# A change to a kernel

A Trainium2 kernel in raw Bass. Each change is traced through the code before it is run; then its result is given, and at the end why.

## The inputs

From the reference program:

~~~python
kernel_name = 'mk_conv_preact_d1_conv_nchw512_a931c7'
_drawn_inputs = setup_inputs
def setup_inputs(seed: int = 0):
    np.random.seed(seed)
    _w = jnp.asarray
    def _rec_inputs():
        import jax
        import jax.numpy as jnp
        _gk = jax.random.key(seed)
        x = -7.109e-05 + 0.9999 * jax.random.normal(jax.random.fold_in(_gk, 1), (8, 512, 128, 128), jnp.float32)
        return x
    x = _rec_inputs()
    def _L0_conv_setup():
        import jax, jax.numpy as jnp
        import numpy as np
        GROUPS = 32
        C = 512
        CG = C // GROUPS
        B, H, W = (8, 128, 128)
        EPS = 1e-05
        def _gn(x, w, b):
            m = jnp.mean(x, axis=(2, 3), keepdims=True)
            v = jnp.mean((x - m) ** 2, axis=(2, 3), keepdims=True)
            xn = (x - m) * jax.lax.rsqrt(v + EPS)
            return xn * w[None, :, None, None] + b[None, :, None, None]
        def _conv1x1(x, w, b):
            return jnp.einsum('nchw,oc->nohw', x, w) + b[None, :, None, None]
        key = jax.random.key(seed)
        ks = jax.random.split(key, 12)
        s = lambda k, shape: jax.random.normal(k, shape, dtype=jnp.float32) * 0.05
        return {'x': jax.random.normal(ks[0], (B, C, H, W), dtype=jnp.float32), 'w_cc': s(ks[1], (CG, 2 * CG)), 'b_cc': s(ks[2], (CG,)), 'gn1_w': jnp.ones((CG,), jnp.float32), 'gn1_b': jnp.zeros((CG,), jnp.float32), 'w_s1': s(ks[3], (CG, CG)), 'b_s1': s(ks[4], (CG,)), 'w_ph': s(ks[5], (CG, CG)), 'b_ph': s(ks[6], (CG,)), 'w_pw': s(ks[7], (CG, CG)), 'b_pw': s(ks[8], (CG,)), 'w_s3': s(ks[9], (CG, CG, 3, 3)), 'b_s3': s(ks[10], (CG,)), 'gn2_w': jnp.ones((CG,), jnp.float32), 'gn2_b': jnp.zeros((CG,), jnp.float32)}
    _L0_conv_all = _L0_conv_setup()
    _L0_conv_in = {k: v for k, v in _L0_conv_all.items() if k in ('w_cc', 'b_cc', 'gn1_w', 'gn1_b', 'w_s1', 'b_s1', 'w_ph', 'b_ph', 'w_pw', 'b_pw', 'w_s3', 'b_s3', 'gn2_w', 'gn2_b', )}
    del _L0_conv_all
    return {
        "x": x,
        "L0_conv_w_cc": _L0_conv_in["w_cc"],
        "L0_conv_b_cc": _L0_conv_in["b_cc"],
        "L0_conv_gn1_w": _L0_conv_in["gn1_w"],
        "L0_conv_gn1_b": _L0_conv_in["gn1_b"],
        "L0_conv_w_s1": _L0_conv_in["w_s1"],
        "L0_conv_b_s1": _L0_conv_in["b_s1"],
        "L0_conv_w_ph": _L0_conv_in["w_ph"],
        "L0_conv_b_ph": _L0_conv_in["b_ph"],
        "L0_conv_w_pw": _L0_conv_in["w_pw"],
        "L0_conv_b_pw": _L0_conv_in["b_pw"],
        "L0_conv_w_s3": _L0_conv_in["w_s3"],
        "L0_conv_b_s3": _L0_conv_in["b_s3"],
        "L0_conv_gn2_w": _L0_conv_in["gn2_w"],
        "L0_conv_gn2_b": _L0_conv_in["gn2_b"],
    }
def setup_inputs(seed=0):
    import zlib
    import numpy as np
    out = dict(_drawn_inputs(seed))
    spreads = {'L0_conv_gn1_w': (1.0, 0.2),
     'L0_conv_gn1_b': (0.0, 0.8),
     'L0_conv_gn2_w': (1.0, 0.6),
     'L0_conv_gn2_b': (0.0, 0.8)}
    factors = {'L0_conv_w_s1': 22.983,
     'L0_conv_b_s1': 8.0,
     'L0_conv_w_ph': 8.0,
     'L0_conv_b_ph': 8.0,
     'L0_conv_w_pw': 8.0,
     'L0_conv_b_pw': 8.0,
     'L0_conv_b_s3': 64.0}
    for name, (base, spread) in spreads.items():
        noise = np.random.default_rng([zlib.crc32(name.encode()), seed]).standard_normal(out[name].shape)
        drawn = base * np.exp(spread * noise) if base else spread * noise
        out[name] = jnp.asarray(drawn.astype(out[name].dtype))
    for name, factor in factors.items():
        out[name] = (out[name] * factor).astype(out[name].dtype)
    return out
~~~

## The kernel

This version passes the check below. Parts that the changes do not touch are left out, as marked.

~~~python
from contextlib import ExitStack
import concourse.bass as bass
from concourse import mybir
F32 = mybir.dt.float32
BF16 = mybir.dt.bfloat16
ALU = mybir.AluOpType
ACT = mybir.ActivationFunctionType
AX_X = mybir.AxisListType.X
P = 128
N, C, HT, W = 8, 512, 128, 128
CG = 16
RB = P // CG
NB = HT // RB
GROUPS = N * C // CG
PIX = HT * W
WP = W + 2
UNITS = GROUPS // 2
XS = 4
EPS = 1e-5
KW = 3
HALO = 2 * CG * KW
HALF = 2
BB = 4
RUN = (NB - 2) * WP + W
W_LOADS = 6
PER = 4
def conv_attention(nc, x, by_channel, wconv, same_channel, row_masks, halo_mask, out):
    x_g = x.rearrange("n (g c) (b r) w -> (n g) r c b w", c=CG, r=RB)
    out_g = out.rearrange("n (g c) (b r) w -> (n g) r c b w", c=CG, r=RB)
    with ExitStack() as ctx:
        def sb(name, shape, dt=F32):
            return ctx.enter_context(nc.sbuf_tensor(name, shape, dt))
        def psum(name, shape):
            return ctx.enter_context(nc.psum_tensor(name, shape, F32))
        def sem(name):
            return ctx.enter_context(nc.semaphore(name))
        xt = sb("xt", [P, XS, 2, NB, W])
        gated = sb("gated", [P, 2, 2, NB, WP])
        halo = sb("halo", [HALO, 2, 2, NB * WP])
        sp_buf = sb("sp_buf", [P, 4, NB, W])
        junk = sb("junk", [P, 3, NB * W], BF16)
        weights = sb("weights", [P, by_channel.shape[1]])
        whalo_in = sb("whalo_in", [HALO, CG])
        masks = sb("masks", [P, 3, RB])
        hmask = sb("hmask", [HALO, RB])
        mask_pix = sb("mask_pix", [P, RB])
        W_conv = sb("W_conv", [P, KW, P])
        w_part = sb("w_part", [P, 2, KW, P])
        W_halo = sb("W_halo", [HALO, P])
        W_s1h = sb("W_s1h", [P, P])
        W_s1w = sb("W_s1w", [P, P])
        W_rows = sb("W_rows", [P, P])
# ... lines 53 to 59 left out
        M_chan = sb("M_chan", [P, P])
        S_chan = sb("S_chan", [P, P])
        sums = sb("sums", [P, 2, 2, NB])
# ... lines 63 to 73 left out
        negm = sb("negm", [P, 4, 2])
# ... lines 75 to 81 left out
        cgate = sb("cgate", [P, 2, 2])
        kfac = sb("kfac", [P, 4, 2])
        consts = sb("consts", [P, 8])
        ssum2 = sb("ssum2", [P, 4, 2])
        share2 = sb("share2", [P, 4, 2])
        negm2 = sb("negm2", [P, 4])
        ssq2 = sb("ssq2", [P, 4])
        var2_e = sb("var2_e", [P, 4])
        rstd2 = sb("rstd2", [P, 4])
        scale2 = sb("scale2", [P, 4])
        bias2 = sb("bias2", [P, 4])
        conv_ps = psum("conv_ps", [P, 2, HALF * BB, W])
        norm_ps = psum("norm_ps", [P, 512])
        pos_ps = psum("pos_ps", [P, 512])
        gn2_ps = psum("gn2_ps", [P, 512])
        cw_ps = psum("cw_ps", [P, 512])
        w_in = sem("w_in")
        w_dve = sem("w_dve")
        w_pe = sem("w_pe")
        w_pool = sem("w_pool")
        x_in = [[sem(f"x_in{s}{j}") for j in range(2)] for s in range(XS)]
        halo_in = [[sem(f"halo_in{s}{j}") for j in range(2)] for s in range(2)]
        stored = [sem(f"stored{s}") for s in range(4)]
        sums_done = sem("sums_done")
        tot_done = sem("tot_done")
# ... lines 107 to 120 left out
        mod_done = sem("mod_done")
        conv_mm = sem("conv_mm")
        evac = sem("evac")
        mean2_mm = sem("mean2_mm")
        maxima_mm = sem("maxima_mm")
        negm2_done = sem("negm2_done")
        sq2_done = sem("sq2_done")
# ... lines 128 to 138 left out
        cgn = sem("cgn")
        cgate_done = sem("cgate_done")
        kfac_done = sem("kfac_done")
        def later(n, first):
            return not isinstance(n, int) or n >= first
        def real(u):
            return not isinstance(u, int) or 0 <= u < UNITS
        def turns(eng, body):
            first, last = 1, (UNITS - 4) // PER
            for t in range(-3, first * PER):
                body(t, t % PER)
            with eng.Fori(first, last) as turn:
                for q in range(PER):
                    body(turn * PER + q, q)
            for t in range(last * PER, UNITS + 1):
                body(t, t % PER)
# ... lines 155 to 160 left out
        wconv_rep = wconv_rep.rearrange("p (kw kh o) -> p kw kh o", kw=KW, kh=3)
        V = {n: vec[:, i:i + 1] for i, n in enumerate(_VECS)}
        MAXIMA = slice(2, 2 + 2 * RB)
        VAR2 = slice(2, 3)
        block = ctx.enter_context(nc.Block())
        @block.sync
        def _(sp):
            sp.dma_start(weights[:].rearrange("p k -> p () k"), by_channel.rearrange("c k -> c () k").to_broadcast(
                [CG, RB, by_channel.shape[1]])).then_inc(w_in, 16)
            hv = wconv.rearrange("c (kw kh o) -> (c kw) kh o", kw=KW, kh=3)
            sp.dma_start(whalo_in[0:HALO // 2, :], hv[:, 0, :]).then_inc(w_in, 16)
            sp.dma_start(whalo_in[HALO // 2:HALO, :], hv[:, 2, :]).then_inc(w_in, 16)
            sp.dma_start(S_chan[:, :], same_channel).then_inc(w_in, 16)
            sp.dma_start(masks[:], row_masks).then_inc(w_in, 16)
            sp.dma_start(hmask[:, :], halo_mask).then_inc(w_in, 16)
            def body(t, q):
                u, s = t - 1, (q - 1) % XS
                v, vs = t + 3, (q + 3) % XS
                h, hs = t + 1, (q + 1) % 2
                def group(rows, n):
                    size = CG * PIX
                    at = n * size if isinstance(n, int) else sp.snap(n * size)
                    first = rows[0, 0]
                    return [bass.AP(tensor=first.tensor, offset=at + r * W, ap=[list(d) for d in first.ap])
                            for r in range(RB)]
                def load(j):
                    if real(v):
                        come = group(x_g, 2 * v + j)
                        if later(v, XS):
                            sp.wait_ge(final, 2 * (v - XS) + j + 1)
                        for r in range(RB):
                            sp.dma_start(xt[r:P:RB, vs, j], come[r]).then_inc(x_in[vs][j], 16)
                def store(j):
                    if real(u):
                        g = 2 * (s % 2) + j
                        to = group(out_g, 2 * u + j)
                        sp.wait_ge(final, 2 * u + j + 1)
                        for r in range(RB):
                            sp.dma_start(to[r], sp_buf[r:P:RB, g]).then_inc(stored[g], 16)
                def halo_rows(j):
                    if real(h):
                        flat = gated[:, hs, j].rearrange("p b w -> p (b w)")
                        sp.wait_ge(mod_done, 2 * h + j + 1)
                        for side in range(2):
                            row = RB - 1 if side == 0 else 0
                            src = flat[row:P:RB, 0:NB * WP]
                            at = 0 if side == 0 else WP
                            shifts = bass.AP(tensor=src.tensor, offset=src.offset + at,
                                             ap=[list(src.ap[0]), [1, KW], [1, RUN]])
                            to = WP if side == 0 else 0
                            sp.dma_start(halo[side * CG * KW:(side + 1) * CG * KW, hs, j, to:to + RUN],
                                         shifts).then_inc(halo_in[hs][j], 16)
                load(0)
                store(0)
                halo_rows(0)
                halo_rows(1)
                load(1)
                store(1)
            turns(sp, body)
            for g in range(4):
                sp.wait_ge(stored[g], 16 * RB * (GROUPS // 4))
        @block.gpsimd
        def _(pool):
            nc.gpsimd.memset(M_all[:, :], 1.0 / (CG * PIX)).then_inc(w_pool, 1)
            for i, value in enumerate((-0.5, 1.0 / (NB * W), 1.0, EPS)):
                nc.gpsimd.memset(consts[:, 2 * i:2 * i + 2], value).then_inc(w_pool, 1)
            nc.gpsimd.memset(halo[:], 0.0).then_inc(w_pool, 1)
            pool.wait_ge(w_pool, 6)
            pool.wait_ge(w_in, 16 * W_LOADS)
            def rstd2_power(u, s, j):
                g = 2 * (s % 2) + j
# ... lines 232 to 269 left out
            def gate_products(u, s, j):
                d = s % 2
                if j == 0:
                    pool.wait_ge(ghr_done, u + 1)
                    pool.wait_ge(gates_done, 4 * u + 4)
                    if later(u, 2):
                        pool.wait_ge(conv_mm, 4 * (u - 2) + 4)
                nc.gpsimd.tensor_tensor(gated[:, d, j, :, 1:1 + W],
                                        gate_w[:, d, j].unsqueeze(1).to_broadcast([P, NB, W]),
                                        gate_hr[:, d, j].unsqueeze(2).to_broadcast([P, NB, W]),
                                        ALU.mult).then_inc(gp_done, 1)
# ... lines 281 to 307 left out
        @block.scalar
        def _(act):
            act.wait_ge(w_in, 16 * W_LOADS)
            act.wait_ge(w_pool, 6)
            def evacuate(u, s, h):
                j, k = h // 2, h % 2
                g = 2 * (s % 2) + j
                act.wait_ge(conv_mm, 4 * u + h + 1)
                if k == 0:
                    if later(u, 2):
                        act.wait_ge(stored[g], 8 * RB * (u - s % 2))
                nc.scalar.activation(sp_buf[:, g, k * 8:k * 8 + 8], conv_ps[:, h % 2], ACT.Identity,
                                     bias=V["b_s3"], accum_out=ssum2[:, g, k:k + 1]).then_inc(evac, 1)
            def square2(u, s, j):
                g = 2 * (s % 2) + j
                n = 2 * u + j
                if j == 0:
                    act.wait_ge(mean2_mm, 2 * u + 1)
                else:
                    act.wait_ge(mean2_mm, 2 * u + 2)
                if later(n, 4):
                    act.wait_ge(sig2, n - 3)
                nc.scalar.activation(share2[:, g], gn2_ps[:, 0:2], ACT.Copy, scale=-1.0,
                                     accum_out=negm2[:, g:g + 1]).then_inc(negm2_done, 1)
                act.wait_ge(negm2_done, n + 1)
                act.wait_ge(evac, 2 * n + 2)
                if later(n, 1):
                    act.wait_ge(sq2_done, n)
                nc.scalar.activation(junk[:, 2], sp_buf[:, g].rearrange("p b w -> p (b w)"), ACT.Square,
                                     bias=negm2[:, g:g + 1], accum_out=ssq2[:, g:g + 1]).then_inc(sq2_done, 1)
            def variance2(u, s, j):
                g = 2 * (s % 2) + j
                n = 2 * u + j
                act.wait_ge(var2_mm, n + 1)
                if later(n, 4):
                    act.wait_ge(rstd2_done, n - 3)
                nc.scalar.activation(var2_e[:, g:g + 1], gn2_ps[:, VAR2], ACT.Identity,
                                     bias=consts[:, 6:7]).then_inc(var2_done, 1)
            def spatial_gate(u, s, j):
                g = 2 * (s % 2) + j
                n = 2 * u + j
                act.wait_ge(rstd2_done, n + 1)
                if later(n, 4):
                    act.wait_ge(sig2, n - 3)
                nc.scalar.activation(scale2[:, g:g + 1], rstd2[:, g:g + 1], ACT.Copy,
                                     scale=V["gn2_w"]).then_inc(aff2, 1)
                act.wait_ge(aff2, 2 * n + 1)
                nc.scalar.activation(bias2[:, g:g + 1], negm2[:, g:g + 1], ACT.Identity,
                                     scale=scale2[:, g:g + 1], bias=V["gn2_b"]).then_inc(aff2, 1)
                act.wait_ge(aff2, 2 * n + 2)
                act.wait_ge(sq2_done, n + 1)
                flat = sp_buf[:, g].rearrange("p b w -> p (b w)")
                nc.scalar.activation(flat, flat, ACT.Sigmoid, scale=scale2[:, g:g + 1],
                                     bias=bias2[:, g:g + 1]).then_inc(sig2, 1)
            def body(t, q):
                a, sa = t + 1, (q + 1) % XS
                da = sa % 2
                b, sb_ = t - 1, (q - 1) % XS
                if real(b):
                    evacuate(b, sb_, 3)
                if real(a):
                    act.wait_ge(mean_mm, a + 1)
                    if later(a, 4):
# ... lines 371 to 377 left out
                        nc.scalar.activation(junk[:, j], xt[:, sa, j].rearrange("p b w -> p (b w)"), ACT.Square,
                                             bias=negm[:, sa, j:j + 1],
                                             accum_out=ssq[:, da, j:j + 1]).then_inc(sq_done, 1)
                if real(b):
                    square2(b, sb_, 1)
                if real(t):
                    evacuate(t, q, 0)
                if real(a):
                    pos = pos_ps[:, 0:2 * (NB + W)].rearrange("p (j n) -> p j n", j=2)
                    act.wait_ge(pos_mm, a + 1)
# ... lines 388 to 393 left out
                    for j in range(2):
                        nc.scalar.activation(gate_w[:, da, j], pos[:, j, NB:NB + W], ACT.Sigmoid,
                                             scale=rstd[:, sa, j:j + 1], bias=b_pos[:, 1:2]).then_inc(gates_done, 1)
                if real(b):
                    variance2(b, sb_, 1)
                if real(t):
                    evacuate(t, q, 1)
                if real(b):
                    spatial_gate(b, sb_, 1)
                if real(t):
                    square2(t, q, 0)
                if real(t):
                    evacuate(t, q, 2)
                    variance2(t, q, 0)
                    spatial_gate(t, q, 0)
                if real(a):
                    act.wait_ge(cgn, 9 * a + 9)
                    if later(a, 2):
                        act.wait_ge(kfac_done, a - 1)
# ... lines 413 to 415 left out
        def _(dve):
            made = [0]
            def link(ins):
                made[0] += 1
                ins.then_inc(w_dve, 1)
                dve.wait_ge(w_dve, made[0])
            dve.wait_ge(w_in, 16 * W_LOADS)
            def expand(dst, rep, mask, parts=P):
                link(nc.vector.tensor_tensor(dst.rearrange("p (o r) -> p o r", r=RB),
                                             rep.unsqueeze(2).to_broadcast([parts, CG, RB]),
                                             mask.unsqueeze(1).to_broadcast([parts, CG, RB]), ALU.mult))
            for kw in range(KW):
                expand(W_conv[:, kw], wconv_rep[:, kw, 1], masks[:, 1])
                for i, kh in enumerate((0, 2)):
                    expand(w_part[:, i, kw], wconv_rep[:, kw, kh], masks[:, kh])
                    link(nc.vector.tensor_tensor(W_conv[:, kw], W_conv[:, kw], w_part[:, i, kw], ALU.add))
            expand(W_halo[:, :], whalo_in[:, :], hmask[:, :], HALO)
            expand(W_s1h[:, :], ws1_rep[:, :], masks[:, 1])
            expand(W_ph[:, :], wph_rep[:, :], masks[:, 1])
            expand(W_pw[:, :], wpw_rep[:, :], masks[:, 1])
            expand(W_gmp[:, :], wcc_rep[:, 1], masks[:, 1])
            for dst, rep in ((W_s1w, ws1_rep[:, :]), (W_gap, wcc_rep[:, 0])):
                link(nc.vector.tensor_scalar(dst[:, :].rearrange("p (o r) -> p o r", r=RB),
                                             rep.unsqueeze(2).to_broadcast([P, CG, RB]), 1.0 / RB, None, ALU.mult))
            link(nc.vector.tensor_scalar(M_chan[:, :], S_chan[:, :], 1.0 / PIX, None, ALU.mult))
            link(nc.vector.tensor_scalar(mask_pix[:, :], masks[:, 1], float(PIX), None, ALU.mult))
            dve.wait_ge(w_pe, 1)
            link(nc.vector.tensor_copy(W_rows_m[:, :], pos_ps[:, 0:P]))
            link(nc.vector.tensor_copy(W_cols_m[:, :], pos_ps[:, P:2 * P]))
            link(nc.vector.tensor_scalar(W_rows[:, :], pos_ps[:, 0:P], 1.0 / W, None, ALU.mult))
            link(nc.vector.tensor_scalar(W_cols[:, :], pos_ps[:, P:2 * P], 1.0 / NB, None, ALU.mult))
            link(nc.vector.tensor_tensor(b_pos[:, :], pos_ps[:, 2 * P:2 * P + 2], vec[:, 4:6], ALU.add))
            for s in range(2):
                for col in (0, WP - 1):
                    link(nc.vector.memset(gated[:, s, :, :, col:col + 1], 0.0))
            def finish(u, s, j):
                g = 2 * (s % 2) + j
                n = 2 * u + j
# ... lines 454 to 460 left out
            def body(t, q):
# ... lines 462 to 487 left out
                def modulate(j):
                    if real(a):
                        dve.wait_ge(gp_done, 2 * a + j + 1)
                        nc.vector.scalar_tensor_tensor(gated[:, da, j, :, 1:1 + W], xt[:, sa, j],
                                                       negm[:, sa, j:j + 1], gated[:, da, j, :, 1:1 + W],
                                                       ALU.add, ALU.mult).then_inc(mod_done, 1)
                row_sums(0)
                if real(a):
# ... lines 496 to 540 left out
            turns(dve, body)
        @block.tensor
        def _(pe):
            pe.wait_ge(w_dve, 24)
            nc.tensor.matmul(pos_ps[:, 0:P], W_s1h[:, :], W_ph[:, :], start=True, stop=True)
            nc.tensor.matmul(pos_ps[:, P:2 * P], W_s1w[:, :], W_pw[:, :], start=True, stop=True)
            nc.tensor.matmul(pos_ps[:, 2 * P:2 * P + 1], W_ph[:, :], V["b_s1"], start=True, stop=True)
            nc.tensor.matmul(pos_ps[:, 2 * P + 1:2 * P + 2], W_pw[:, :], V["b_s1"], start=True,
                             stop=True).then_inc(w_pe, 1)
            pe.wait_ge(w_dve, 29)
            pe.wait_ge(w_pool, 6)
            pos = pos_ps[:, 0:2 * (NB + W)].rearrange("p (j n) -> p j n", j=2)
            def mm(ps, lhsT, rhs, start=True, stop=True):
                return nc.tensor.matmul(ps, lhsT, rhs, start=start, stop=stop)
            def body(t, q):
# ... lines 556 to 558 left out
                def mean():
                    if real(a):
                        pe.wait_ge(tot_done, a + 1)
                        if later(a, 1):
                            pe.wait_ge(var_done, a)
                        mm(norm_ps[:, 0:2], M_all[:, :], tot[:, da]).then_inc(mean_mm, 1)
                def maxima():
                    if real(a):
                        pe.wait_ge(mxx_done, a + 1)
                        if later(a, 1):
                            pe.wait_ge(ch_done, a)
                        mm(cw_ps[:, MAXIMA], M_chan[:, :], maxima_in[:, da]).then_inc(maxima_mm, 1)
                def mean2(u, s, j):
                    if real(u):
                        n = 2 * u + j
                        pe.wait_ge(evac, 2 * n + 2)
                        if later(n, 1):
                            pe.wait_ge(var2_done, n)
                        mm(gn2_ps[:, 0:2], M_chan[:, :], ssum2[:, 2 * (s % 2) + j]).then_inc(mean2_mm, 1)
                def var2(u, s, j):
                    if real(u):
                        g = 2 * (s % 2) + j
                        n = 2 * u + j
                        pe.wait_ge(sq2_done, n + 1)
                        pe.wait_ge(negm2_done, n + 1)
                        mm(gn2_ps[:, VAR2], M_chan[:, :], ssq2[:, g:g + 1]).then_inc(var2_mm, 1)
                def variance():
                    if real(a):
                        pe.wait_ge(sq_done, 2 * a + 2)
                        pe.wait_ge(negm_done, a + 1)
                        mm(norm_ps[:, 2:4], M_all[:, :], ssq[:, da]).then_inc(var_mm, 1)
                def positions():
                    if real(a):
                        pe.wait_ge(sums_done, 2 * a + 2)
                        pe.wait_ge(fold4_done, 2 * a + 2)
                        pe.wait_ge(negm_done, a + 1)
                        if later(a, 1):
                            pe.wait_ge(gates_done, 4 * a)
                        shift = negm[:, sa].unsqueeze(2)
                        mm(pos[:, :, 0:NB], W_rows[:, :], sums[:, da], stop=False)
                        mm(pos[:, :, 0:NB], W_rows_m[:, :], shift.to_broadcast([P, 2, NB]), start=False)
                        for i in range(4):
                            mm(pos[:, :, NB:NB + W], W_cols[:, :], fold4[:, da, :, i], start=i == 0, stop=False)
                        mm(pos[:, :, NB:NB + W], W_cols_m[:, :], shift.to_broadcast([P, 2, W]),
                           start=False).then_inc(pos_mm, 1)
                def channel():
                    if real(a):
                        pe.wait_ge(cin, 3 * a + 3)
                        pe.wait_ge(gmx_done, a + 1)
                        mm(cw_ps[:, 0:2], W_gap[:, :], gap_n[:, da], stop=False)
                        mm(cw_ps[:, 0:2], W_gmp[:, :], gmx_n[:, da], start=False).then_inc(ch_mm, 1)
                def conv(h, first, last):
                    if not real(t):
                        return
                    j, k = h // 2, h % 2
                    d = q % 2
                    if first == 0:
                        pe.wait_ge(mod_done, 2 * t + j + 1)
                        if later(4 * t + h, 2):
                            pe.wait_ge(evac, 4 * t + h - 1)
                    for i in range(first, last):
                        w, bank = i // 2, i % 2
                        band = (2 * k + bank) * BB
                        o = conv_ps[:, h % 2, bank * BB:(bank + 1) * BB]
                        if w < KW:
                            mm(o, W_conv[:, w], gated[:, d, j, band:band + BB, w:w + W],
                               start=w == 0, stop=False)
                        else:
                            if bank == 0:
                                pe.wait_ge(halo_in[d][j], 16 * (t - d) + 32)
                            rows = halo[:, d, j].rearrange("p (b w) -> p b w", w=WP)
                            ins = mm(o, W_halo[:, :], rows[:, band:band + BB, 0:W], start=False)
                    if last == 8:
                        ins.then_inc(conv_mm, 1)
                mean()
                conv(0, 0, 2)
                maxima()
                conv(0, 2, 4)
                mean2(b, sb_, 1)
                conv(0, 4, 7)
                variance()
                conv(0, 7, 8)
                positions()
                conv(1, 0, 1)
                var2(b, sb_, 1)
                conv(1, 1, 7)
                channel()
                conv(1, 7, 8)
                conv(2, 0, 3)
                mean2(t, q, 0)
                conv(2, 3, 8)
                conv(3, 0, 4)
                var2(t, q, 0)
                conv(3, 4, 8)
            turns(pe, body)
_VECS = ["b_cc", "gn1_w", "gn1_b", "b_s1", "b_ph", "b_pw", "b_s3", "gn2_w", "gn2_b"]
def kernel(**inputs):
    import numpy as np
    import concourse.bacc as bacc
    from concourse.bass_utils import run_bass_kernel_spmd
    def get(name):
        return np.asarray(inputs["L0_conv_" + name])
    r = np.arange(P) % RB
    o = np.arange(RB)
    same_channel = (np.arange(P)[:, None] // RB == np.arange(P)[None, :] // RB).astype(np.float32)
    row_masks = np.stack([o[None, :] == (r[:, None] + 1 - kh) for kh in range(3)], 1).astype(np.float32)
    halo_mask = np.zeros((HALO, RB), np.float32)
    halo_mask[:HALO // 2, 0] = 1
    halo_mask[HALO // 2:, RB - 1] = 1
    wconv = get("w_s3").transpose(1, 3, 2, 0).reshape(CG, KW * 3 * CG)
    arrays = {
        "x": np.asarray(inputs["x"]),
        "by_channel": np.concatenate([get("w_cc").reshape(CG, 2, CG).transpose(2, 1, 0).reshape(CG, 2 * CG),
                                      wconv, get("w_s1"), get("w_ph").T, get("w_pw").T,
                                      np.stack([get(n) for n in _VECS], 1)], 1),
        "wconv": wconv,
        "same_channel": same_channel,
        "row_masks": row_masks.reshape(P, 3 * RB),
        "halo_mask": halo_mask,
    }
    arrays = {f"in_{n}": np.ascontiguousarray(a) for n, a in arrays.items()}
    nc = bacc.Bacc("TRN2", target_bir_lowering=False, num_devices=1)
    t = {n[3:]: nc.dram_tensor(n, a.shape, mybir.dt.from_np(a.dtype), kind="ExternalInput").ap()
         for n, a in arrays.items()}
    out = nc.dram_tensor("out_0", (N, C, HT, W), F32, kind="ExternalOutput").ap()
    conv_attention(nc, t["x"], t["by_channel"], t["wconv"],
                   t["same_channel"], t["row_masks"], t["halo_mask"], out)
    res = run_bass_kernel_spmd(nc, [arrays], core_ids=[0])
    return res.results[0]["out_0"]
~~~

## The check

Each version is built for the chip and then run in the instruction-level simulator with its race detector on. The run must end, and the outputs must be finite and agree with the reference within bounds. A version can fail by a data race, a semaphore race, a deadlock, NaN or inf, wrong values, a read of memory that it has not written, or a refusal by the build. The simulator fills memory that was never written with NaN and refuses most reads of bytes that still belong to an earlier tile. The race detector takes semaphore waits and drains, with what follows from them, as order. Queue order serves between TensorE's matmuls and transposes, except in the row-tile case below; on another engine it does not order a compute instruction's write after an earlier compute instruction's read, whatever the distance. It also counts as data races, when nothing orders them, two engines on one PSUM bank and 32-partition quadrant, reads included; two matmuls from different row tiles of one tiling mode into one bank and quadrant; and two Pool instructions in which different Q7 cores both read or both write the same 16 partitions, the cores being counted from each operand's start partition. A wait on an engine's compute instruction covers its earlier compute instructions. Most reads of SBUF or PSUM bytes last written under another tensor's name are refused, padding included.

## Change 1, to the kernel above

~~~diff
--- before.py
+++ after.py
@@ -18,13 +18,14 @@
 XS = 4
 EPS = 1e-5
 KW = 3
-HALO = 2 * CG * KW
-HALF = 2
 BB = 4
-RUN = (NB - 2) * WP + W
-W_LOADS = 6
+BANKS = NB // BB
+PAIRS = RB // 2
+QUAD = 2 * CG
+ROW_TILE = P // 2
+W_LOADS = 3
 PER = 4
-def conv_attention(nc, x, by_channel, wconv, same_channel, row_masks, halo_mask, out):
+def conv_attention(nc, x, by_channel, same_channel, row_masks, out):
     x_g = x.rearrange("n (g c) (b r) w -> (n g) r c b w", c=CG, r=RB)
     out_g = out.rearrange("n (g c) (b r) w -> (n g) r c b w", c=CG, r=RB)
     with ExitStack() as ctx:
@@ -35,18 +36,14 @@
         def sem(name):
             return ctx.enter_context(nc.semaphore(name))
         xt = sb("xt", [P, XS, 2, NB, W])
-        gated = sb("gated", [P, 2, 2, NB, WP])
-        halo = sb("halo", [HALO, 2, 2, NB * WP])
+        gated = sb("gated", [P, 2, 2, NB + 2, WP])
         sp_buf = sb("sp_buf", [P, 4, NB, W])
         junk = sb("junk", [P, 3, NB * W], BF16)
         weights = sb("weights", [P, by_channel.shape[1]])
-        whalo_in = sb("whalo_in", [HALO, CG])
         masks = sb("masks", [P, 3, RB])
-        hmask = sb("hmask", [HALO, RB])
         mask_pix = sb("mask_pix", [P, RB])
         W_conv = sb("W_conv", [P, KW, P])
         w_part = sb("w_part", [P, 2, KW, P])
-        W_halo = sb("W_halo", [HALO, P])
         W_s1h = sb("W_s1h", [P, P])
         W_s1w = sb("W_s1w", [P, P])
         W_rows = sb("W_rows", [P, P])
@@ -82,15 +79,15 @@
         cgate = sb("cgate", [P, 2, 2])
         kfac = sb("kfac", [P, 4, 2])
         consts = sb("consts", [P, 8])
-        ssum2 = sb("ssum2", [P, 4, 2])
-        share2 = sb("share2", [P, 4, 2])
+        ssum2 = sb("ssum2", [P, 4, BANKS])
+        share2 = sb("share2", [P, 4, BANKS])
         negm2 = sb("negm2", [P, 4])
         ssq2 = sb("ssq2", [P, 4])
         var2_e = sb("var2_e", [P, 4])
         rstd2 = sb("rstd2", [P, 4])
         scale2 = sb("scale2", [P, 4])
         bias2 = sb("bias2", [P, 4])
-        conv_ps = psum("conv_ps", [P, 2, HALF * BB, W])
+        conv_ps = psum("conv_ps", [P, BANKS, BB, W])
         norm_ps = psum("norm_ps", [P, 512])
         pos_ps = psum("pos_ps", [P, 512])
         gn2_ps = psum("gn2_ps", [P, 512])
@@ -100,7 +97,6 @@
         w_pe = sem("w_pe")
         w_pool = sem("w_pool")
         x_in = [[sem(f"x_in{s}{j}") for j in range(2)] for s in range(XS)]
-        halo_in = [[sem(f"halo_in{s}{j}") for j in range(2)] for s in range(2)]
         stored = [sem(f"stored{s}") for s in range(4)]
         sums_done = sem("sums_done")
         tot_done = sem("tot_done")
@@ -121,6 +117,7 @@
         mod_done = sem("mod_done")
         conv_mm = sem("conv_mm")
         evac = sem("evac")
+        slot_free = sem("slot_free")
         mean2_mm = sem("mean2_mm")
         maxima_mm = sem("maxima_mm")
         negm2_done = sem("negm2_done")
@@ -139,6 +136,9 @@
         cgn = sem("cgn")
         cgate_done = sem("cgate_done")
         kfac_done = sem("kfac_done")
+        def row_partitions(r):
+            at = QUAD * (r // 2) + r % 2
+            return slice(at, QUAD * (r // 2 + 1), 2)
         def later(n, first):
             return not isinstance(n, int) or n >= first
         def real(u):
@@ -161,22 +161,16 @@
         wconv_rep = wconv_rep.rearrange("p (kw kh o) -> p kw kh o", kw=KW, kh=3)
         V = {n: vec[:, i:i + 1] for i, n in enumerate(_VECS)}
         MAXIMA = slice(2, 2 + 2 * RB)
-        VAR2 = slice(2, 3)
+        VAR2 = slice(BANKS, BANKS + 1)
         block = ctx.enter_context(nc.Block())
         @block.sync
         def _(sp):
-            sp.dma_start(weights[:].rearrange("p k -> p () k"), by_channel.rearrange("c k -> c () k").to_broadcast(
-                [CG, RB, by_channel.shape[1]])).then_inc(w_in, 16)
-            hv = wconv.rearrange("c (kw kh o) -> (c kw) kh o", kw=KW, kh=3)
-            sp.dma_start(whalo_in[0:HALO // 2, :], hv[:, 0, :]).then_inc(w_in, 16)
-            sp.dma_start(whalo_in[HALO // 2:HALO, :], hv[:, 2, :]).then_inc(w_in, 16)
+            sp.dma_start(weights[:, :], by_channel).then_inc(w_in, 16)
             sp.dma_start(S_chan[:, :], same_channel).then_inc(w_in, 16)
             sp.dma_start(masks[:], row_masks).then_inc(w_in, 16)
-            sp.dma_start(hmask[:, :], halo_mask).then_inc(w_in, 16)
             def body(t, q):
                 u, s = t - 1, (q - 1) % XS
                 v, vs = t + 3, (q + 3) % XS
-                h, hs = t + 1, (q + 1) % 2
                 def group(rows, n):
                     size = CG * PIX
                     at = n * size if isinstance(n, int) else sp.snap(n * size)
@@ -189,31 +183,16 @@
                         if later(v, XS):
                             sp.wait_ge(final, 2 * (v - XS) + j + 1)
                         for r in range(RB):
-                            sp.dma_start(xt[r:P:RB, vs, j], come[r]).then_inc(x_in[vs][j], 16)
+                            sp.dma_start(xt[row_partitions(r), vs, j], come[r]).then_inc(x_in[vs][j], 16)
                 def store(j):
                     if real(u):
                         g = 2 * (s % 2) + j
                         to = group(out_g, 2 * u + j)
                         sp.wait_ge(final, 2 * u + j + 1)
                         for r in range(RB):
-                            sp.dma_start(to[r], sp_buf[r:P:RB, g]).then_inc(stored[g], 16)
-                def halo_rows(j):
-                    if real(h):
-                        flat = gated[:, hs, j].rearrange("p b w -> p (b w)")
-                        sp.wait_ge(mod_done, 2 * h + j + 1)
-                        for side in range(2):
-                            row = RB - 1 if side == 0 else 0
-                            src = flat[row:P:RB, 0:NB * WP]
-                            at = 0 if side == 0 else WP
-                            shifts = bass.AP(tensor=src.tensor, offset=src.offset + at,
-                                             ap=[list(src.ap[0]), [1, KW], [1, RUN]])
-                            to = WP if side == 0 else 0
-                            sp.dma_start(halo[side * CG * KW:(side + 1) * CG * KW, hs, j, to:to + RUN],
-                                         shifts).then_inc(halo_in[hs][j], 16)
+                            sp.dma_start(to[r], sp_buf[row_partitions(r), g]).then_inc(stored[g], 16)
                 load(0)
                 store(0)
-                halo_rows(0)
-                halo_rows(1)
                 load(1)
                 store(1)
             turns(sp, body)
@@ -224,8 +203,7 @@
             nc.gpsimd.memset(M_all[:, :], 1.0 / (CG * PIX)).then_inc(w_pool, 1)
             for i, value in enumerate((-0.5, 1.0 / (NB * W), 1.0, EPS)):
                 nc.gpsimd.memset(consts[:, 2 * i:2 * i + 2], value).then_inc(w_pool, 1)
-            nc.gpsimd.memset(halo[:], 0.0).then_inc(w_pool, 1)
-            pool.wait_ge(w_pool, 6)
+            pool.wait_ge(w_pool, 5)
             pool.wait_ge(w_in, 16 * W_LOADS)
             def rstd2_power(u, s, j):
                 g = 2 * (s % 2) + j
@@ -273,8 +251,8 @@
                     pool.wait_ge(ghr_done, u + 1)
                     pool.wait_ge(gates_done, 4 * u + 4)
                     if later(u, 2):
-                        pool.wait_ge(conv_mm, 4 * (u - 2) + 4)
-                nc.gpsimd.tensor_tensor(gated[:, d, j, :, 1:1 + W],
+                        pool.wait_ge(conv_mm, 8 * (u - 2) + 8)
+                nc.gpsimd.tensor_tensor(gated[:, d, j, 1:1 + NB, 1:1 + W],
                                         gate_w[:, d, j].unsqueeze(1).to_broadcast([P, NB, W]),
                                         gate_hr[:, d, j].unsqueeze(2).to_broadcast([P, NB, W]),
                                         ALU.mult).then_inc(gp_done, 1)
@@ -308,15 +286,15 @@
         @block.scalar
         def _(act):
             act.wait_ge(w_in, 16 * W_LOADS)
-            act.wait_ge(w_pool, 6)
-            def evacuate(u, s, h):
-                j, k = h // 2, h % 2
+            act.wait_ge(w_pool, 5)
+            def evacuate(u, s, n):
+                j, k = n // BANKS, n % BANKS
                 g = 2 * (s % 2) + j
-                act.wait_ge(conv_mm, 4 * u + h + 1)
+                act.wait_ge(conv_mm, 8 * u + n + 1)
                 if k == 0:
                     if later(u, 2):
                         act.wait_ge(stored[g], 8 * RB * (u - s % 2))
-                nc.scalar.activation(sp_buf[:, g, k * 8:k * 8 + 8], conv_ps[:, h % 2], ACT.Identity,
+                nc.scalar.activation(sp_buf[:, g, k * BB:(k + 1) * BB], conv_ps[:, k], ACT.Identity,
                                      bias=V["b_s3"], accum_out=ssum2[:, g, k:k + 1]).then_inc(evac, 1)
             def square2(u, s, j):
                 g = 2 * (s % 2) + j
@@ -327,10 +305,10 @@
                     act.wait_ge(mean2_mm, 2 * u + 2)
                 if later(n, 4):
                     act.wait_ge(sig2, n - 3)
-                nc.scalar.activation(share2[:, g], gn2_ps[:, 0:2], ACT.Copy, scale=-1.0,
+                nc.scalar.activation(share2[:, g], gn2_ps[:, 0:BANKS], ACT.Copy, scale=-1.0,
                                      accum_out=negm2[:, g:g + 1]).then_inc(negm2_done, 1)
                 act.wait_ge(negm2_done, n + 1)
-                act.wait_ge(evac, 2 * n + 2)
+                act.wait_ge(evac, BANKS * (n + 1))
                 if later(n, 1):
                     act.wait_ge(sq2_done, n)
                 nc.scalar.activation(junk[:, 2], sp_buf[:, g].rearrange("p b w -> p (b w)"), ACT.Square,
@@ -364,7 +342,7 @@
                 da = sa % 2
                 b, sb_ = t - 1, (q - 1) % XS
                 if real(b):
-                    evacuate(b, sb_, 3)
+                    evacuate(b, sb_, 7)
                 if real(a):
                     act.wait_ge(mean_mm, a + 1)
                     if later(a, 4):
@@ -378,10 +356,11 @@
                         nc.scalar.activation(junk[:, j], xt[:, sa, j].rearrange("p b w -> p (b w)"), ACT.Square,
                                              bias=negm[:, sa, j:j + 1],
                                              accum_out=ssq[:, da, j:j + 1]).then_inc(sq_done, 1)
+                if real(t):
+                    evacuate(t, q, 0)
+                    evacuate(t, q, 1)
                 if real(b):
                     square2(b, sb_, 1)
-                if real(t):
-                    evacuate(t, q, 0)
                 if real(a):
                     pos = pos_ps[:, 0:2 * (NB + W)].rearrange("p (j n) -> p j n", j=2)
                     act.wait_ge(pos_mm, a + 1)
@@ -394,18 +373,21 @@
                     for j in range(2):
                         nc.scalar.activation(gate_w[:, da, j], pos[:, j, NB:NB + W], ACT.Sigmoid,
                                              scale=rstd[:, sa, j:j + 1], bias=b_pos[:, 1:2]).then_inc(gates_done, 1)
+                if real(t):
+                    evacuate(t, q, 2)
                 if real(b):
                     variance2(b, sb_, 1)
                 if real(t):
-                    evacuate(t, q, 1)
+                    evacuate(t, q, 3)
                 if real(b):
                     spatial_gate(b, sb_, 1)
                 if real(t):
+                    evacuate(t, q, 4)
                     square2(t, q, 0)
-                if real(t):
-                    evacuate(t, q, 2)
+                    evacuate(t, q, 5)
                     variance2(t, q, 0)
                     spatial_gate(t, q, 0)
+                    evacuate(t, q, 6)
                 if real(a):
                     act.wait_ge(cgn, 9 * a + 9)
                     if later(a, 2):
@@ -420,23 +402,27 @@
                 ins.then_inc(w_dve, 1)
                 dve.wait_ge(w_dve, made[0])
             dve.wait_ge(w_in, 16 * W_LOADS)
-            def expand(dst, rep, mask, parts=P):
-                link(nc.vector.tensor_tensor(dst.rearrange("p (o r) -> p o r", r=RB),
-                                             rep.unsqueeze(2).to_broadcast([parts, CG, RB]),
-                                             mask.unsqueeze(1).to_broadcast([parts, CG, RB]), ALU.mult))
+            def expand(dst, rep, mask):
+                by_row = mask.rearrange("p (q t) -> p q t", t=2)
+                for pair in range(PAIRS):
+                    link(nc.vector.tensor_tensor(
+                        dst[:, QUAD * pair:QUAD * (pair + 1)].rearrange("p (o t) -> p o t", t=2),
+                        rep.unsqueeze(2).to_broadcast([P, CG, 2]),
+                        by_row[:, pair].unsqueeze(1).to_broadcast([P, CG, 2]), ALU.mult))
             for kw in range(KW):
                 expand(W_conv[:, kw], wconv_rep[:, kw, 1], masks[:, 1])
                 for i, kh in enumerate((0, 2)):
                     expand(w_part[:, i, kw], wconv_rep[:, kw, kh], masks[:, kh])
                     link(nc.vector.tensor_tensor(W_conv[:, kw], W_conv[:, kw], w_part[:, i, kw], ALU.add))
-            expand(W_halo[:, :], whalo_in[:, :], hmask[:, :], HALO)
             expand(W_s1h[:, :], ws1_rep[:, :], masks[:, 1])
             expand(W_ph[:, :], wph_rep[:, :], masks[:, 1])
             expand(W_pw[:, :], wpw_rep[:, :], masks[:, 1])
             expand(W_gmp[:, :], wcc_rep[:, 1], masks[:, 1])
             for dst, rep in ((W_s1w, ws1_rep[:, :]), (W_gap, wcc_rep[:, 0])):
-                link(nc.vector.tensor_scalar(dst[:, :].rearrange("p (o r) -> p o r", r=RB),
-                                             rep.unsqueeze(2).to_broadcast([P, CG, RB]), 1.0 / RB, None, ALU.mult))
+                for pair in range(PAIRS):
+                    link(nc.vector.tensor_scalar(
+                        dst[:, QUAD * pair:QUAD * (pair + 1)].rearrange("p (o t) -> p o t", t=2),
+                        rep.unsqueeze(2).to_broadcast([P, CG, 2]), 1.0 / RB, None, ALU.mult))
             link(nc.vector.tensor_scalar(M_chan[:, :], S_chan[:, :], 1.0 / PIX, None, ALU.mult))
             link(nc.vector.tensor_scalar(mask_pix[:, :], masks[:, 1], float(PIX), None, ALU.mult))
             dve.wait_ge(w_pe, 1)
@@ -445,9 +431,7 @@
             link(nc.vector.tensor_scalar(W_rows[:, :], pos_ps[:, 0:P], 1.0 / W, None, ALU.mult))
             link(nc.vector.tensor_scalar(W_cols[:, :], pos_ps[:, P:2 * P], 1.0 / NB, None, ALU.mult))
             link(nc.vector.tensor_tensor(b_pos[:, :], pos_ps[:, 2 * P:2 * P + 2], vec[:, 4:6], ALU.add))
-            for s in range(2):
-                for col in (0, WP - 1):
-                    link(nc.vector.memset(gated[:, s, :, :, col:col + 1], 0.0))
+            link(nc.vector.memset(gated[:].rearrange("p s j b w -> p (s j b w)"), 0.0))
             def finish(u, s, j):
                 g = 2 * (s % 2) + j
                 n = 2 * u + j
@@ -488,8 +472,8 @@
                 def modulate(j):
                     if real(a):
                         dve.wait_ge(gp_done, 2 * a + j + 1)
-                        nc.vector.scalar_tensor_tensor(gated[:, da, j, :, 1:1 + W], xt[:, sa, j],
-                                                       negm[:, sa, j:j + 1], gated[:, da, j, :, 1:1 + W],
+                        nc.vector.scalar_tensor_tensor(gated[:, da, j, 1:1 + NB, 1:1 + W], xt[:, sa, j],
+                                                       negm[:, sa, j:j + 1], gated[:, da, j, 1:1 + NB, 1:1 + W],
                                                        ALU.add, ALU.mult).then_inc(mod_done, 1)
                 row_sums(0)
                 if real(a):
@@ -541,14 +525,14 @@
             turns(dve, body)
         @block.tensor
         def _(pe):
-            pe.wait_ge(w_dve, 24)
+            pe.wait_ge(w_dve, 68)
             nc.tensor.matmul(pos_ps[:, 0:P], W_s1h[:, :], W_ph[:, :], start=True, stop=True)
             nc.tensor.matmul(pos_ps[:, P:2 * P], W_s1w[:, :], W_pw[:, :], start=True, stop=True)
             nc.tensor.matmul(pos_ps[:, 2 * P:2 * P + 1], W_ph[:, :], V["b_s1"], start=True, stop=True)
             nc.tensor.matmul(pos_ps[:, 2 * P + 1:2 * P + 2], W_pw[:, :], V["b_s1"], start=True,
                              stop=True).then_inc(w_pe, 1)
-            pe.wait_ge(w_dve, 29)
-            pe.wait_ge(w_pool, 6)
+            pe.wait_ge(w_dve, 74)
+            pe.wait_ge(w_pool, 5)
             pos = pos_ps[:, 0:2 * (NB + W)].rearrange("p (j n) -> p j n", j=2)
             def mm(ps, lhsT, rhs, start=True, stop=True):
                 return nc.tensor.matmul(ps, lhsT, rhs, start=start, stop=stop)
@@ -571,10 +555,10 @@
                 def mean2(u, s, j):
                     if real(u):
                         n = 2 * u + j
-                        pe.wait_ge(evac, 2 * n + 2)
+                        pe.wait_ge(evac, BANKS * (n + 1))
                         if later(n, 1):
                             pe.wait_ge(var2_done, n)
-                        mm(gn2_ps[:, 0:2], M_chan[:, :], ssum2[:, 2 * (s % 2) + j]).then_inc(mean2_mm, 1)
+                        mm(gn2_ps[:, 0:BANKS], M_chan[:, :], ssum2[:, 2 * (s % 2) + j]).then_inc(mean2_mm, 1)
                 def var2(u, s, j):
                     if real(u):
                         g = 2 * (s % 2) + j
@@ -607,49 +591,55 @@
                         pe.wait_ge(gmx_done, a + 1)
                         mm(cw_ps[:, 0:2], W_gap[:, :], gap_n[:, da], stop=False)
                         mm(cw_ps[:, 0:2], W_gmp[:, :], gmx_n[:, da], start=False).then_inc(ch_mm, 1)
-                def conv(h, first, last):
-                    if not real(t):
-                        return
-                    j, k = h // 2, h % 2
-                    d = q % 2
-                    if first == 0:
-                        pe.wait_ge(mod_done, 2 * t + j + 1)
-                        if later(4 * t + h, 2):
-                            pe.wait_ge(evac, 4 * t + h - 1)
-                    for i in range(first, last):
-                        w, bank = i // 2, i % 2
-                        band = (2 * k + bank) * BB
-                        o = conv_ps[:, h % 2, bank * BB:(bank + 1) * BB]
-                        if w < KW:
-                            mm(o, W_conv[:, w], gated[:, d, j, band:band + BB, w:w + W],
-                               start=w == 0, stop=False)
-                        else:
-                            if bank == 0:
-                                pe.wait_ge(halo_in[d][j], 16 * (t - d) + 32)
-                            rows = halo[:, d, j].rearrange("p (b w) -> p b w", w=WP)
-                            ins = mm(o, W_halo[:, :], rows[:, band:band + BB, 0:W], start=False)
-                    if last == 8:
+                def tiles(u, d, n, half, kw, start):
+                    j, k = n // BANKS, n % BANKS
+                    for o in range(PAIRS):
+                        band = 1 + BB * k
+                        if half == 1 and o == 0:
+                            band -= 1
+                        if half == 0 and o == PAIRS - 1:
+                            band += 1
+                        rows = slice(ROW_TILE * half, ROW_TILE * (half + 1))
+                        cols = slice(QUAD * o, QUAD * (o + 1))
+                        ins = mm(conv_ps[cols, k], W_conv[rows, kw, cols],
+                                 gated[rows, d, j, band:band + BB, kw:kw + W], start=start and kw == 0,
+                                 stop=not start and kw == KW - 1)
+                    return ins
+                def slot(n, first=0, last=KW):
+                    if real(t) and first == 0:
+                        if n % BANKS == 0:
+                            pe.wait_ge(mod_done, 2 * t + n // BANKS + 1)
+                        if later(8 * t + n, BANKS):
+                            pe.wait_ge(evac, 8 * t + n - BANKS + 1)
+                        pe.sem_inc(slot_free, 1)
+                    for kw in range(first, last):
+                        if real(t):
+                            tiles(t, q % 2, n, 0, kw, True)
+                        if n > 0:
+                            if real(t):
+                                ins = tiles(t, q % 2, n - 1, 1, kw, False)
+                        elif real(b):
+                            ins = tiles(b, sb_ % 2, 7, 1, kw, False)
+                    if last == KW and (real(t) if n > 0 else real(b)):
                         ins.then_inc(conv_mm, 1)
                 mean()
-                conv(0, 0, 2)
                 maxima()
-                conv(0, 2, 4)
+                slot(0)
+                slot(1)
                 mean2(b, sb_, 1)
-                conv(0, 4, 7)
+                positions()
+                slot(2)
+                slot(3, 0, 1)
                 variance()
-                conv(0, 7, 8)
-                positions()
-                conv(1, 0, 1)
+                channel()
+                slot(3, 1, KW)
+                slot(4)
                 var2(b, sb_, 1)
-                conv(1, 1, 7)
-                channel()
-                conv(1, 7, 8)
-                conv(2, 0, 3)
+                slot(5)
                 mean2(t, q, 0)
-                conv(2, 3, 8)
-                conv(3, 0, 4)
+                slot(6)
+                slot(7)
                 var2(t, q, 0)
-                conv(3, 4, 8)
             turns(pe, body)
 _VECS = ["b_cc", "gn1_w", "gn1_b", "b_s1", "b_ph", "b_pw", "b_s3", "gn2_w", "gn2_b"]
 def kernel(**inputs):
@@ -658,30 +648,25 @@
     from concourse.bass_utils import run_bass_kernel_spmd
     def get(name):
         return np.asarray(inputs["L0_conv_" + name])
-    r = np.arange(P) % RB
+    p = np.arange(P)
+    c, r = p % QUAD // 2, 2 * (p // QUAD) + p % 2
     o = np.arange(RB)
-    same_channel = (np.arange(P)[:, None] // RB == np.arange(P)[None, :] // RB).astype(np.float32)
-    row_masks = np.stack([o[None, :] == (r[:, None] + 1 - kh) for kh in range(3)], 1).astype(np.float32)
-    halo_mask = np.zeros((HALO, RB), np.float32)
-    halo_mask[:HALO // 2, 0] = 1
-    halo_mask[HALO // 2:, RB - 1] = 1
+    same_channel = (c[:, None] == c[None, :]).astype(np.float32)
+    row_masks = np.stack([o[None, :] == (r[:, None] + 1 - kh) % RB for kh in range(3)], 1).astype(np.float32)
     wconv = get("w_s3").transpose(1, 3, 2, 0).reshape(CG, KW * 3 * CG)
     arrays = {
         "x": np.asarray(inputs["x"]),
         "by_channel": np.concatenate([get("w_cc").reshape(CG, 2, CG).transpose(2, 1, 0).reshape(CG, 2 * CG),
                                       wconv, get("w_s1"), get("w_ph").T, get("w_pw").T,
-                                      np.stack([get(n) for n in _VECS], 1)], 1),
-        "wconv": wconv,
+                                      np.stack([get(n) for n in _VECS], 1)], 1)[c],
         "same_channel": same_channel,
         "row_masks": row_masks.reshape(P, 3 * RB),
-        "halo_mask": halo_mask,
     }
     arrays = {f"in_{n}": np.ascontiguousarray(a) for n, a in arrays.items()}
     nc = bacc.Bacc("TRN2", target_bir_lowering=False, num_devices=1)
     t = {n[3:]: nc.dram_tensor(n, a.shape, mybir.dt.from_np(a.dtype), kind="ExternalInput").ap()
          for n, a in arrays.items()}
     out = nc.dram_tensor("out_0", (N, C, HT, W), F32, kind="ExternalOutput").ap()
-    conv_attention(nc, t["x"], t["by_channel"], t["wconv"],
-                   t["same_channel"], t["row_masks"], t["halo_mask"], out)
+    conv_attention(nc, t["x"], t["by_channel"], t["same_channel"], t["row_masks"], out)
     res = run_bass_kernel_spmd(nc, [arrays], core_ids=[0])
     return res.results[0]["out_0"]
~~~

### Trace

1. The hunks in order.
 - Constants: `HALO`, `HALF` and `RUN` go. `BANKS`=4, `PAIRS`=4, `QUAD`=32, `ROW_TILE`=64 and `W_LOADS`=3 come in.
 - SBUF: `gated` gets NB+2 blocks. `halo`, `whalo_in`, `hmask` and `W_halo` go. `ssum2` and `share2` widen to 4.
 - PSUM: `conv_ps` becomes [P,4,4,128].
 - Semaphores: `halo_in` goes and `slot_free` is added.
 - `row_partitions` is new, and `VAR2` becomes column 4.
 - SP: three weight loads, a new partition order for loads and stores, and no `halo_rows`.
 - Pool: five memsets, and the `gate_products` wait and output slice.
 - ACT: `evacuate` handles one bank, eight per unit, in a new order.
 - DVE: `expand` works in pairs, one memset covers `gated`, and `modulate` has a new slice.
 - PE: start waits 68, 74 and 5, `mean2` over 4 columns, `tiles` and `slot`, and a new body order.
 - Host: permuted tables.

2. Start-up counts. Each `expand` makes 4 links. Per kw the count is 4 + 2*(4+1) = 14, so three give 42. Four more expands give 58, the two `tensor_scalar` loops 66, and M_chan and mask_pix 68. `pe.wait_ge(w_dve, 68)` fits. Then five links give 73 and the memset gives 74, as waited. Pool makes 1+4=5, and three DMAs bring `w_in` to 48 = 16*3.

3. Space. Per partition `halo` frees 2*2*16*130*4 = 33,280 bytes, while `gated` gains 2*2*2*130*4 = 4,160. `conv_ps` still has four 2 KiB banks beside four single-bank tensors, eight in all.

4. Does the partition map agree everywhere? `row_partitions(3)` starts at 32*1+1=33 and runs to 64 in steps of 2, giving 16 partitions. The host says p=33 has c = 33%32//2 = 0 and r = 2*1+1 = 3, which matches. `expand` puts (o, t) of pair q at column 32q+2o+t, the same map. `by_channel[c]` supplies each partition's own channel row.

5. Are band borders right? The mask is `o == (r+1-kh) % RB`. For kh=0 output row 0 takes r=7, which belongs to the band above. In `tiles`, half=1 and o=0 uses band-1, and rows 4..7 reach outputs 0,1 only by that wrap. For kh=2 output row 7 takes r=0 of the band below. Half=0 and o=3 uses band+1, and rows 0..3 reach outputs 6,7 only by that wrap. Interior links r=3 to output 4 (half 0, o=2) and r=4 to output 3 (half 1, o=1) use the same band. Bands 0 and 17 and both edge columns come from the memset, and both `1:1+NB, 1:1+W` writers leave them zero. The arithmetic holds.

6. Accumulation flags. Half 0 at kw=0 has start=True and writes quadrant o of bank k. Its 4*128 = 512 columns fill one bank, and the zero region is that bank and quadrant. The other five matmuls of the quadrant have start=False. No other start falls on that region before evacuation, because slot n+4 waits for evac.

7. Bank reuse. Slot n waits `evac >= 8t+n-3`. With t=0, n=4 it waits for 1, the evacuation of bank 0. With t=5, n=0 it waits for 37, which covers band 36 (bank 0). With t=127, n=7 it waits for 1020, covering band 1019 (bank 3). `conv_mm` for band n comes at the end of slot n+1. At t=0 slot 0 gives none, slot 1 gives 1, and `evacuate(0,·,0)` waits for 1. The final band gets its count in slot 0 at t=128, 1024, and `evacuate(127,·,7)` waits 8*127+8 = 1024.

8. Is `gated` overwritten early? Band 7 of unit u-2 is read in slot 0 of trip u-1. Pool waits `8*(u-2)+8`, which that slot's last matmul gives. `modulate` follows through `gp_done`.

9. Can PE and ACT lock? ACT's evac 0 and evac 1 need slots 1 and 2. Slot 2 needs evac 8t-1 and slot 3 needs 8t, both met by `evacuate(b, sb_, 7)`. `mean2(b,1)` needs 8t evacuations, also met. Evac 2 needs slot 3, whose later part follows `variance()` and `channel()`. `variance` needs `sq_done`, made before evac 0. `variance2(b,1)` needs `var2(b,1)` after slot 4, which needs evac 8t+1. Evac 4 needs slot 5 (evac 8t+2). `square2(t,0)` needs `mean2(t,0)`, which needs 8t+4, reached by evac 3. Evac 5 needs slot 6, and `variance2(t,0)` needs slot 7 with 8t+4. These two queues advance.
 `channel()` now precedes `var2(b,1)` and waits for `cin`. Whether its producer first serves `rstd2_power(b,1)` lies in left-out lines, so that stays unsettled.

10. `gn2_ps`. Columns 0..3 are written by `mean2` after `var2_done`, and column 4 by `var2` after `negm2_done`. The ACT reads of this bank are therefore closed off. `square2` waits `BANKS*(n+1)` evacuations before reading `sp_buf`.

11. Different row tiles. `rows = slice(ROW_TILE * half, ...)` gives stationary operands starting at partition 0 or 64, two row tiles of one mode (64 rows, 32 columns). Both write `conv_ps[cols, k]`, the same bank and quadrant, for one band. What orders half 0 of band n before half 1 of band n? For t=0:
 - slot 0: half 0 of band 0, kw 0,1,2, into bank 0.
 - slot 1: kw=0, half 0 of band 1 into bank 1 (4 matmuls), then `tiles(t, q % 2, 0, 1, 0, False)` into bank 0.
 Between them stand only `n % BANKS == 0` (false), `later(1, 4)` (false) and `pe.sem_inc(slot_free, 1)`. No wait is executed at all.

12. Do later waits help? At t=5, slot 1 waits `evac >= 38`, band 37, whose `conv_mm` came at the end of slot 6 of trip 4. That covers matmuls up to that slot, not slot 0 of trip 5, which ended just before. The evac wait always reaches back about three slots, while the pair in question lies in neighbouring slots.

13. Could the neighbours order it? Between slots 7 and 0 a full-array `var2` intervenes, and between 1 and 2 `mean2` does. Between slots 0 and 1, and between 6 and 7, no other matmul is issued. Queue order is accepted between TensorE instructions except across row tiles of one mode in one bank and quadrant, so the few matmuls between the two halves give no order.

14. Could `pe.sem_inc(slot_free, 1)` be that order? No line waits on `slot_free`. The Trainium skill's PSUM page treats semaphore ops as sequencer-only instructions that wait for earlier ones to be dispatched, not completed; only an increment attached to the matmul, or a drain, marks completion. If the builder emits this call with a drain, the pairs up to t=127 would be ordered; the printed code does not show one. The same page says different row tiles into one bank and quadrant collide, giving an error or silently wrong sums.

15. Weighing. Layout, counts, borders, bank reuse and the visible queues close. The unclosed place is the hand-over of bank n%4 from row tile 0 to row tile 64 between slots, first met in slot 1 of t=0 and independent of the schedule. The forecast is a data race between matmuls of different row tiles. The remaining doubts are a drain inside `sem_inc` and the unseen producer of `cin`.

Verdict before the run: it fails with a data race (chance of passing: 39 in 100).

### Result

The version failed with a data race.

~~~text
PsumBankConflict: PSUM bank conflict (core 0): PE WRITE(conv_ps) and the earlier PE WRITE(conv_ps) both use PSUM bank 0, partitions 0-31, and nothing orders them: the earlier instruction is PE instruction #27 and engine PE is only synchronized with PE instructions through #16. PSUM collision: two Tensor Engine matmuls from different row tiles (stationary operands at SBUF partitions 0 and 64, tiling mode 64x32) write the same PSUM bank quadrant (partitions 0-31 and 0-31) without ordering. The PE array runs different row tiles of one tiling mode concurrently; on trn2 this is NRT error 1004 (PSUM_COLLISION) at 4 or more fp32 columns per matmul and silently wrong sums at 1-2 columns.
Prior Instruction I-3843 :  PE Matmult out=[dt.float32@conv_ps_set:[[2048, 32], [1, 512]]] in=[dt.float32@gated_set+132:[[9360, 64], [130, 4], [1, 128]], dt.float32@W_conv_set+256:[[384, 64], [1, 32]]] start_tensor_calc=False stop_tensor_calc=False tile_size=(64, 32) tile_position=(0, 0) 
Current Instruction I-3852 :  PE Matmult out=[dt.float32@conv_ps_set:[[2048, 32], [1, 512]]] in=[dt.float32@gated_set+599040:[[9360, 64], [130, 4], [1, 128]], dt.float32@W_conv_set+24576:[[384, 64], [1, 32]]] start_tensor_calc=False stop_tensor_calc=False tile_size=(64, 32) tile_position=(64, 0) 
~~~

## Trying a fix

Step 11 found it. Prior I-3843 (PE #27, `gated` +132, `W_conv` +256) is band 0's half 0 at kw=2. Current I-3852 (`gated` +599040 = 64*9360) is half 1 at kw=0. The detached `pe.sem_inc(slot_free, 1)` orders neither; a matmul-attached increment and a wait can.

~~~diff
--- before.py
+++ after.py
@@ -612,8 +612,11 @@
                         if later(8 * t + n, BANKS):
                             pe.wait_ge(evac, 8 * t + n - BANKS + 1)
-                        pe.sem_inc(slot_free, 1)
                     for kw in range(first, last):
                         if real(t):
-                            tiles(t, q % 2, n, 0, kw, True)
+                            own = tiles(t, q % 2, n, 0, kw, True)
+                            if kw == KW - 1:
+                                own.then_inc(slot_free, 1)
+                        if kw == 0 and (real(t) if n > 0 else real(b)):
+                            pe.wait_ge(slot_free, 8 * t + n)
                         if n > 0:
                             if real(t):
~~~

Band 8t+n-1's last half-0 matmul makes count 8t+n, so waiting for it orders every half-0 tile before half 1. Slot 1 of t=0 waits for 1; the tail at t=128 waits for 1024. The current slot's increment follows that wait at kw=2, so the counts do not race. The wait needs only earlier PE work. A hidden deadlock through `channel()` and the left-out producer of `cin` remains the main risk. Chance of passing: 85 in 100.

The patched version passed the check.

The run confirms that the 8t+n counts and the attached increment order each band's halves, and that the order of `channel()` runs through in the simulator; the patched version was not run on a chip. The patch cures the fault. The wait also holds back whatever PE issues behind it, but both row tiles stay in use, and half 0 of one band may still run beside half 1 of the band before, since they lie in different banks.

## Why change 1 failed

The rule that decides the case stands in the check, the message and the Trainium skill's PSUM page: matmuls from different row tiles of one tiling mode into one bank and quadrant need synchronization. Before the change every convolution matmul started at partition 0, so queue order was enough. If two such matmuls overlap on a chip, the page gives error 1004 at 4 or more columns, and these have 512. Whether this pair does overlap was not measured.

The trace in hindsight. The forecast before the first run was right. Steps 11 and 12 decided it, and both hold: no wait stands between the halves at t=0, and the `evac` wait reaches back too far to help in later trips.

Step 14's doubt about a drain in `sem_inc` is settled by the message, in which PE is synchronized only through #16 while the earlier matmul is #27. Step 9 left the producer of `cin` to left-out lines. The patched version keeps that order of `channel()` and `var2(b, sb_, 1)` and ran through, which settles it for the simulator.

To carry over. When matmuls from different row tiles of one tiling mode write one bank and quadrant, as when a full-array accumulation is split, check that a wait on completion, or a drain, stands wherever the writes pass from one row tile to the other. Queue order, or a semaphore increment that nothing waits on, does not supply it.
